# A change to a kernel

A Trainium2 kernel in Tile for eight cores. Each change is traced through the code before it is run; then its result is given, and at the end why.

## The reference

~~~python
import numpy as np
import jax
import jax.numpy as jnp
def _softmax(x, axis=-1):
    return jax.nn.softmax(x, axis=axis)
def _gelu(x):
    return jax.nn.gelu(x, approximate=True)
def _silu(x):
    return jax.nn.silu(x)
def _sigmoid(x):
    return jax.nn.sigmoid(x)
def _layernorm(x, axis=-1, eps=1e-05):
    m = jnp.mean(x, axis=axis, keepdims=True)
    v = jnp.var(x, axis=axis, keepdims=True)
    return (x - m) / jnp.sqrt(v + eps)
def _scatter_add(tgt, idx, src, axis=0):
    return tgt.at[idx].add(src)
def _segment_sum(src, seg, n):
    return jax.ops.segment_sum(src, seg, n)
kernel_name = 'mk_seq_postln_d1_jaxref_r8_f42381'
def setup_float32(seed: int=0):
    np.random.seed(seed)
    _w = jnp.asarray
    def _L0_attn_setup():
        import jax, jax.numpy as jnp
        import numpy as np
        HIDDEN = 512
        NUM_HEADS = 32
        HEAD_DIM = HIDDEN // NUM_HEADS
        def _fp8_roundtrip(x):
            return x.astype(jnp.float8_e4m3fn).astype(jnp.float32)
        key = jax.random.key(0)
        ks = jax.random.split(key, 10)
        B, S = (2, 512)
        hidden_states = jax.random.normal(ks[0], (B, S, HIDDEN), dtype=jnp.float32)
        scale = 0.02
        def lin(kw, kb):
            w = jax.random.normal(kw, (HIDDEN, HIDDEN), dtype=jnp.float32) * scale
            b = jax.random.normal(kb, (HIDDEN,), dtype=jnp.float32) * scale
            return (w, b)
        wq, bq = lin(ks[1], ks[2])
        wk, bk = lin(ks[3], ks[4])
        wv, bv = lin(ks[5], ks[6])
        wl, bl = lin(ks[7], ks[8])
        wq, bq = (_fp8_roundtrip(wq), _fp8_roundtrip(bq))
        wk, bk = (_fp8_roundtrip(wk), _fp8_roundtrip(bk))
        wv, bv = (_fp8_roundtrip(wv), _fp8_roundtrip(bv))
        return {'hidden_states': hidden_states, 'wq': wq, 'bq': bq, 'wk': wk, 'bk': bk, 'wv': wv, 'bv': bv, 'wl': wl, 'bl': bl}
    _L0_attn_in = _L0_attn_setup()
    def _L0_ffn_setup():
        import jax, jax.numpy as jnp
        import numpy as np
        NF4_CODE = jnp.array([-1.0, -0.6961928009986877, -0.5250730514526367, -0.39491748809814453, -0.28444138169288635, -0.18477343022823334, -0.09105003625154495, 0.0, 0.07958029955625534, 0.16093020141124725, 0.24611230194568634, 0.33791524171829224, 0.44070982933044434, 0.5626170039176941, 0.7229568362236023, 1.0], dtype=jnp.float32)
        BLOCKSIZE = 64
        def nf4_quant_dequant(w):
            shape = w.shape
            flat = w.reshape(-1, BLOCKSIZE)
            absmax = jnp.max(jnp.abs(flat), axis=1, keepdims=True)
            normalized = flat / jnp.where(absmax == 0, 1.0, absmax)
            bounds = (NF4_CODE[:-1] + NF4_CODE[1:]) * 0.5
            idx = jnp.searchsorted(bounds, normalized)
            return (NF4_CODE[idx] * absmax).reshape(shape)
        key = jax.random.key(0)
        k1, k2, k3, kx = jax.random.split(key, 4)
        D, H = (512, 1376)
        scale = 0.02
        w1 = jax.random.normal(k1, (H, D), jnp.float32) * scale
        w2 = jax.random.normal(k2, (H, D), jnp.float32) * scale
        w3 = jax.random.normal(k3, (D, H), jnp.float32) * scale
        x = jax.random.normal(kx, (2, 256, D), jnp.float32)
        return {'x': x, 'w1': w1, 'w2': w2, 'w3': w3}
    _L0_ffn_in = _L0_ffn_setup()
    _d = {'L0_attn_hidden_states': _L0_attn_in['hidden_states'], 'L0_attn_wq': _L0_attn_in['wq'], 'L0_attn_bq': _L0_attn_in['bq'], 'L0_attn_wk': _L0_attn_in['wk'], 'L0_attn_bk': _L0_attn_in['bk'], 'L0_attn_wv': _L0_attn_in['wv'], 'L0_attn_bv': _L0_attn_in['bv'], 'L0_attn_wl': _L0_attn_in['wl'], 'L0_attn_bl': _L0_attn_in['bl'], 'L0_ffn_w1': _L0_ffn_in['w1'], 'L0_ffn_w2': _L0_ffn_in['w2'], 'L0_ffn_w3': _L0_ffn_in['w3']}
    _x0 = _d['L0_attn_hidden_states']
    _d['L0_attn_hidden_states'] = jax.random.normal(jax.random.fold_in(jax.random.key(0), 1), (4, 512, 512), dtype=_x0.dtype)
    del _x0
    return _d
def reference_float32(L0_attn_hidden_states, L0_attn_wq, L0_attn_bq, L0_attn_wk, L0_attn_bk, L0_attn_wv, L0_attn_bv, L0_attn_wl, L0_attn_bl, L0_ffn_w1, L0_ffn_w2, L0_ffn_w3):
    def _L0_attn_ref(hidden_states, wq, bq, wk, bk, wv, bv, wl, bl):
        import jax, jax.numpy as jnp
        import numpy as np
        HIDDEN = 512
        NUM_HEADS = 32
        HEAD_DIM = HIDDEN // NUM_HEADS
        def _fp8_roundtrip(x):
            return x.astype(jnp.float8_e4m3fn).astype(jnp.float32)
        B, S, E = hidden_states.shape
        H, D = (NUM_HEADS, HEAD_DIM)
        q = (hidden_states @ wq.T + bq).reshape(B, S, H, D)
        k = (hidden_states @ wk.T + bk).reshape(B, S, H, D)
        v = (hidden_states @ wv.T + bv).reshape(B, S, H, D)
        latent = hidden_states @ wl.T + bl
        scores = jnp.einsum('bshd,bstd->bsht', q, k) / np.sqrt(D).astype(np.float32)
        probs = jax.nn.softmax(scores, axis=-1)
        context = jnp.einsum('bsht,bstd->bshd', probs, v).reshape(B, S, E)
        return context
    def _L0_ffn_ref(x, w1, w2, w3):
        import jax, jax.numpy as jnp
        import numpy as np
        NF4_CODE = jnp.array([-1.0, -0.6961928009986877, -0.5250730514526367, -0.39491748809814453, -0.28444138169288635, -0.18477343022823334, -0.09105003625154495, 0.0, 0.07958029955625534, 0.16093020141124725, 0.24611230194568634, 0.33791524171829224, 0.44070982933044434, 0.5626170039176941, 0.7229568362236023, 1.0], dtype=jnp.float32)
        BLOCKSIZE = 64
        def nf4_quant_dequant(w):
            shape = w.shape
            flat = w.reshape(-1, BLOCKSIZE)
            absmax = jnp.max(jnp.abs(flat), axis=1, keepdims=True)
            normalized = flat / jnp.where(absmax == 0, 1.0, absmax)
            bounds = (NF4_CODE[:-1] + NF4_CODE[1:]) * 0.5
            idx = jnp.searchsorted(bounds, normalized)
            return (NF4_CODE[idx] * absmax).reshape(shape)
        dq1 = nf4_quant_dequant(w1)
        dq2 = nf4_quant_dequant(w2)
        dq3 = nf4_quant_dequant(w3)
        gate = jnp.einsum('bsd,hd->bsh', x, dq1)
        up = jnp.einsum('bsd,hd->bsh', x, dq2)
        h = jax.nn.silu(gate) * up
        return jnp.einsum('bsh,dh->bsd', h, dq3)
    x = L0_attn_hidden_states
    x = _layernorm(x + _L0_attn_ref(x, L0_attn_wq, L0_attn_bq, L0_attn_wk, L0_attn_bk, L0_attn_wv, L0_attn_bv, L0_attn_wl, L0_attn_bl), axis=-1)
    x = _layernorm(x + _L0_ffn_ref(x, L0_ffn_w1, L0_ffn_w2, L0_ffn_w3), axis=-1)
    return x
_drawn_inputs = setup_float32
def setup_float32(seed=0):
    import zlib
    import numpy as np
    out = dict(_drawn_inputs(seed))
    spreads = {}
    factors = {'L0_attn_wq': 3.195,
     'L0_attn_bq': 8.0,
     'L0_attn_wk': 2.993,
     'L0_attn_bk': 8.0,
     'L0_attn_bv': 8.0}
    for name, (base, spread) in spreads.items():
        noise = np.random.default_rng([zlib.crc32(name.encode()), seed]).standard_normal(out[name].shape)
        drawn = base * np.exp(spread * noise) if base else spread * noise
        out[name] = jnp.asarray(drawn.astype(out[name].dtype))
    for name, factor in factors.items():
        out[name] = (out[name] * factor).astype(out[name].dtype)
    return out
def setup_inputs():
    return {k: jnp.asarray(v).astype(jnp.bfloat16) for k, v in setup_float32(0).items()}
def reference(**inputs):
    out = reference_float32(**{k: v.astype(jnp.float32) for k, v in inputs.items()})
    return jax.tree.map(lambda v: v.astype(jnp.bfloat16), out)
~~~

## The kernel

This version passes the check below.

~~~python
import numpy as np
from concourse import mybir
from concourse.libnrt import PhysicalAddress, get_dma_mask_from_physical, logical_to_physical_core_id
from concourse.masks import make_identity
bf = mybir.dt.bfloat16
f32 = mybir.dt.float32
i16 = mybir.dt.int16
A = mybir.AluOpType
F = mybir.ActivationFunctionType
X = mybir.AxisListType.X
NF4 = np.array([-1.0, -0.6961928009986877, -0.5250730514526367, -0.39491748809814453,
                -0.28444138169288635, -0.18477343022823334, -0.09105003625154495, 0.0,
                0.07958029955625534, 0.16093020141124725, 0.24611230194568634,
                0.33791524171829224, 0.44070982933044434, 0.5626170039176941,
                0.7229568362236023, 1.0], dtype=np.float32)
BOUNDS = (NF4[:-1] + NF4[1:]) * np.float32(0.5)
KEY = 32767.0
GROUPS = [list(range(8))]
ACT_A = (3, 6, 9, 12)
ACT_B = (0, 3, 5, 7, 9, 11, 14)
def _bf16(v):
    u = np.array(v, np.float32).view(np.uint32)
    u = (u + 0x7FFF + ((u >> 16) & 1)) & 0xFFFF0000
    return float(u.astype(np.uint32).view(np.float32))
def _steps():
    out = [None] * 15
    at = 0.0
    for k in range(7, 15):
        d = _bf16(float(NF4[k + 1]) - at)
        at += d
        out[k] = (float(BOUNDS[k]) * KEY, A.is_gt, d)
    at = 0.0
    for k in range(6, -1, -1):
        d = _bf16(float(NF4[k]) - at)
        at += d
        out[k] = (float(BOUNDS[k]) * KEY, A.is_le, d)
    return out
def input_shard_spec():
    a = ("core_a", "core_b", "hbm")
    return {
        "L0_attn_hidden_states": (("core_a", "core_b"), "hbm", None),
        "L0_ffn_w1": (None, a),
        "L0_ffn_w2": (None, a),
        "L0_ffn_w3": (a, None),
    }
def kernel(tc, ins, outs):
    nc = tc.nc
    E = mybir.EngineType
    with tc.sbuf_pool(name="cst", bufs=1) as cst, tc.sbuf_pool(name="wk", bufs=2) as wk, \
            tc.sbuf_pool(name="stp", bufs=11) as stp, tc.psum_pool(name="pp", bufs=1) as pp, \
            tc.manual_schedule(engines={E.PE, E.Activation, E.DVE, E.Pool, E.SP}):
        _body(tc, ins, outs, cst, wk, stp, pp)
def _body(tc, ins, outs, cst, wk, stp, pp):
    nc = tc.nc
    E = mybir.EngineType
    V, S, P, T = nc.vector, nc.scalar, nc.gpsimd, nc.tensor
    x = ins["L0_attn_hidden_states"].rearrange("a s c -> (a s) c")
    w1, w2, w3 = ins["L0_ffn_w1"], ins["L0_ffn_w2"], ins["L0_ffn_w3"]
    out = outs[0].rearrange("a s c -> (a s) c")
    steps = _steps()
    def banks(b, n, name, dt=f32):
        return pp.tile([128, n, 512 if dt == f32 else 1024], dt, name=name, offset=2048 * b)
    warm = cst.tile([128, 512], bf, name="warm")
    V.memset(warm[:], 0.0)
    act0 = cst.tile([128, 1], f32, name="act0")
    wa = cst.tile([128, 2, 11, 64], bf, name="wa")
    for i, w in enumerate((w1, w2)):
        nc.sync.dma_start(out=wa[0:125, i, :, :], in_=w[0:1375, :].rearrange("(p t) c -> p t c", t=11))
        nc.scalar.dma_start(out=wa[125:128, i, :, :], in_=w[1375:1376, :].unsqueeze(0).broadcast_to([3, 11, 64]))
    S.activation(act0[:], warm[:, 0:1], F.Exp)
    xT = cst.tile([128, 4, 256], bf, name="xT")
    wqkvT = [cst.tile([128, 4, 512], bf, name=f"w{n}T") for n in "qkv"]
    nc.sync.dma_start_transpose(wqkvT[0][:], ins["L0_attn_wq"][:, :])
    nc.sync.dma_start_transpose(xT[:], x)
    nc.sync.dma_start_transpose(wqkvT[1][:], ins["L0_attn_wk"][:, :])
    nc.sync.dma_start_transpose(wqkvT[2][:], ins["L0_attn_wv"][:, :])
    wb = cst.tile([128, 26, 32], bf, name="wb")
    V.memset(wb[:], 0.0)
    w3f = w3.rearrange("d h -> (d h)").rearrange("(r f) -> r f", f=2752)
    wbf = wb[:].rearrange("p b c -> p (b c)")
    nc.sync.dma_start(out=wbf[0:32, 32:800], in_=w3f[:, 0:768])
    nc.sync.dma_start(out=wbf[32:64, 0:832], in_=w3f[:, 1344:2176])
    nc.sync.dma_start(out=wbf[64:96, 32:672], in_=w3f[:, 768:1408])
    nc.sync.dma_start(out=wbf[96:128, 0:640], in_=w3f[:, 2112:2752])
    xtok = cst.tile([128, 2, 512], bf, name="xtok")
    nc.sync.dma_start(out=xtok[:], in_=x.rearrange("(t p) c -> p t c", p=128))
    ident = cst.tile([128, 128], bf, name="ident")
    make_identity(nc, ident[:])
    bias = cst.tile([128, 3, 512], bf, name="bias")
    for i, n in enumerate("qkv"):
        src = ins[f"L0_attn_b{n}"].rearrange("(a n) -> a n", a=1)
        u = (0, 64, 0)[i]
        nc.gpsimd.dma_start(out=bias[u:u + 33:32, i, :], in_=src.broadcast_to([2, 512]))
    one0 = cst.tile([128, 128], bf, name="one0")
    V.memset(one0[:], 1.0)
    eps = cst.tile([128, 1], f32, name="eps")
    V.memset(eps[:], 1e-5)
    nhalf = cst.tile([128, 1], f32, name="nhalf")
    V.memset(nhalf[:], -0.5)
    thr = cst.tile([128, 15], f32, name="thr")
    scaled = {}
    for k in sorted(set(ACT_A) | set(ACT_B)):
        V.memset(thr[:, k:k + 1], -steps[k][0])
        scaled[k] = cst.tile([128, 128], bf, name=f"sc{k}")
        V.tensor_scalar(scaled[k][:], ident[:], abs(steps[k][2]) * 0.5, None, op0=A.mult)
    base = {name: sum(steps[k][2] * 0.5 for k in ks) for name, ks in (("a", ACT_A), ("b", ACT_B))}
    basea = cst.tile([128, 1], f32, name="basea")
    V.memset(basea[:], base["a"])
    qd = cst.tile([128, 16, 32, 2], bf, name="qd")
    kd = []
    for t in range(2):
        z = cst.tile([128, 16, 32, 2], bf, name=f"kd{t}")
        P.memset(z[:, :, 16 - 16 * t:32 - 16 * t, :].rearrange("p a d b -> p a (d b)"), 0.0)
        kd.append(z)
    v2, v2z = [], []
    for t in range(2):
        z = cst.tile([128, 32, 18], bf, name=f"v2{t}")
        P.memset(z[:, :, 16:18], 1.0)
        v2.append(z)
        v2z.append(cst.tile([128, 32, 4, 18], bf, name=f"v2z{t}"))
    P.memset(v2z[0][:].rearrange("p j c d -> p (j c d)").bitcast(f32), 0.0)
    class Dequant:
        def __init__(self, name, keyf, width, act, matmuls, pool):
            self.name, self.keyf, self.width, self.mm, self.pool = name, keyf, width, matmuls, pool
            self.dve = [k for k in range(15) if k not in act]
            self.act = list(act)
            self.left = 15
            self.begun = None
            self.n = 0
            self.todo = []
        def _acc(self, src, eye):
            self.mm(src, eye, self.n == 0, self.n == self.left - 1)
            self.n += 1
        def step(self, n=1):
            for _ in range(n):
                k = self.dve.pop(0)
                th, op, d = steps[k]
                src = self.pool.tile([128, self.width], bf, name="step" + self.name)
                V.tensor_scalar(src[:], self.keyf, th, d, op0=op, op1=A.mult)
                self.todo.append((src, ident))
        def pool_step(self):
            th, op, d = steps[self.dve.pop(0)]
            src = self.pool.tile([128, self.width], bf, name="step" + self.name)
            self.todo.append((src, ident))
            def half(i):
                c = slice(self.width // 2 * i, self.width // 2 * (i + 1))
                P.tensor_scalar(src[:, c], self.keyf[:, c], th, d, op0=op, op1=A.mult)
            half(0)
            return lambda: half(1)
        def sign(self):
            k = self.act.pop(0)
            src = self.pool.tile([128, self.width], bf, name="step" + self.name)
            S.activation(src[:], self.keyf, F.Sign, bias=thr[:, k:k + 1])
            self.todo.append((src, scaled[k]))
        def sign_half(self):
            if not self.begun:
                k = self.act.pop(0)
                self.begun = (k, self.pool.tile([128, self.width], bf, name="step" + self.name))
                c = slice(0, self.width // 2)
                k, src = self.begun
            else:
                k, src = self.begun
                self.begun = None
                self.todo.append((src, scaled[k]))
                c = slice(self.width // 2, self.width)
            S.activation(src[:, c], self.keyf[:, c], F.Sign, bias=thr[:, k:k + 1])
        def sum(self, n=1):
            for _ in range(n):
                self._acc(*self.todo.pop(0))
    W12 = cst.tile([128, 8, 1376], bf, name="W12")
    W3T = cst.tile([128, 8, 11, 64], bf, name="W3T")
    every = [cst.tile([128, 8, n], bf, name=f"every{i}") for i, n in enumerate((512, 256, 256))]
    pieces = [(1, slice(a, b), h, 1 + h) for a, b, h in ((0, 64, 0), (64, 128, 0), (0, 64, 1), (64, 128, 1))]
    ama = cst.tile([128, 12, 2], bf, name="ama")
    V.memset(ama[:, 11, :], 0.0)
    keya = cst.tile([128, 11, 2, 64], i16, name="keya")
    rca = cst.tile([128, 11, 2], f32, name="rca")
    for w in range(2):
        V.tensor_reduce(ama[:, 0:11, w], wa[:, w], axis=X, op=A.max, apply_absolute_value=True)
    V.tensor_scalar(rca[:], ama[:, 0:11, :], 1.2e-38, None, op0=A.max)
    V.reciprocal(rca[:], rca[:])
    rck = cst.tile([128, 11], f32, name="rck")
    V.tensor_scalar(rck[:], rca[:, :, 1], KEY, None, op0=A.mult)
    P.tensor_tensor(out=keya[:, 0:7, 1, :], in0=wa[:, 1, 0:7], in1=rck[:, 0:7].unsqueeze(2).broadcast_to([128, 7, 64]),
                    op=A.mult)
    for w, t0 in ((0, 0), (1, 7)):
        V.scalar_tensor_tensor(keya[:, t0:11, w, :], wa[:, w, t0:11], KEY,
                               rca[:, t0:11, w].unsqueeze(2).broadcast_to([128, 11 - t0, 64]), op0=A.mult, op1=A.mult)
    xTp = cst.tile([128, 4, 2, 4, 32], bf, name="xTp")
    for n in range(4):
        P.tensor_copy(xTp[:, n], xT[:, n, :].rearrange("p (t j c) -> p t c j", t=2, c=4))
    P.memset(v2z[1][:].rearrange("p j c d -> p (j c d)").bitcast(f32), 0.0)
    for e in every:
        P.memset(e[:, 1:8, :].rearrange("p r f -> p (r f)").bitcast(f32), 0.0)
    D = [banks(i, 1, f"Da{i}")[:, 0] for i in range(4)]
    def mm_a(src, eye, start, stop):
        for j in range(4):
            n = 384 if j < 3 else 256
            for i in range(4):
                p = slice(32 * i, 32 * i + 32)
                T.matmul(D[i][32 * j:32 * j + 32, 0:n], lhsT=eye[p, p], rhs=src[p, 384 * j:384 * j + n],
                         start=start, stop=stop)
    x1s, x1T = [None, None], cst.tile([128, 2, 8, 128], bf, name="x1T")
    def scale_of(st, act=False):
        mv = wk.tile([128, 2], f32, name="mv")
        V.bn_aggr(mv[:], st[:])
        if act:
            rs = wk.tile([128, 1], f32, name="rs")
            S.activation(rs[:], mv[:, 1:2], F.Abs_reciprocal_sqrt, bias=eps[:])
            return mv, rs
        ve = wk.tile([128, 1], f32, name="ve")
        V.tensor_scalar(ve[:], mv[:, 1:2], 1e-5, None, op0=A.add)
        rs = wk.tile([128, 1], f32, name="rs")
        P.tensor_tensor(out=rs[:], in0=ve[:], in1=nhalf[:], op=A.pow)
        return mv, rs
    def layernorm(r, o):
        st = wk.tile([128, 6], f32, name="st")
        V.bn_stats(st[:], r)
        mv, rs = scale_of(st)
        def normalize(act):
            if not act:
                for c in (slice(0, 256), slice(256, 512)):
                    V.tensor_scalar(o[:, c], r[:, c], mv[:, 0:1], rs[:], op0=A.subtract, op1=A.mult)
                return
            nm = wk.tile([128, 1], f32, name="nm")
            V.tensor_scalar(nm[:], mv[:, 0:1], rs[:], -1.0, op0=A.mult, op1=A.mult)
            S.activation(o, r, F.Identity, scale=rs[:], bias=nm[:])
        return normalize
    qT = cst.tile([128, 32, 32], bf, name="qT")
    kz = cst.tile([128, 2, 32, 32], bf, name="kz")
    def turn(dst, src):
        V.transpose(dst.rearrange("p j h -> p (j h)").bitcast(f32).rearrange("p (j a) -> p a j", a=16),
                    src[:].rearrange("p a d b -> p (a d b)").bitcast(f32).rearrange("p (a d) -> p a d", a=16))
    def proj_bias(jobs):
        for ps, n, u in jobs:
            T.matmul(ps, lhsT=one0[u:u + 1, :], rhs=bias[u:u + 1, n, :], start=True, stop=False)
    def proj(ps, n, t):
        for c in range(4):
            l = xT[:, c, 128 * t:128 * t + 128] if n < 2 else xTp[:, c, t].rearrange("p c j -> p (c j)")
            T.matmul(ps, lhsT=l, rhs=wqkvT[n][:, c, :], start=False, stop=(c == 3))
    def evict_qk(ps, z, t):
        S.copy(z[:, :, 16 * t:16 * t + 16, :].rearrange("p a d b -> p a b d"),
               ps.rearrange("p (a b d) -> p a b d", a=16, b=2))
    def evict_v(ps, t):
        vt = wk.tile([128, 512], bf, name="vt")
        S.copy(vt[:], ps)
        return vt
    def turn_v(vt, t):
        V.transpose(v2[t][:].rearrange("p j d -> p (j d)").bitcast(f32).rearrange("p (j d) -> p d j", d=9)[:, 0:8, :],
                    vt[:].bitcast(f32).rearrange("p (t d) -> p d t", d=8))
    def spread_v(t):
        for c in range(4):
            cs = slice(32 * c, 32 * c + 32)
            P.tensor_copy(v2z[t][cs, :, c, :].bitcast(f32), v2[t][cs, :, :].bitcast(f32))
    def scores(sc, groups):
        for m in range(8):
            for c in range(4):
                for g in groups:
                    gs = slice(32 * g, 32 * g + 32)
                    o = sc[g][32 * c:32 * c + 32].rearrange("p (t m s) -> p t m s", t=2, m=8)
                    T.matmul(o[:, :, m, :], lhsT=qT[gs, 4 * m + c, :],
                             rhs=kz[gs, :, 4 * m + c, :], start=(m == 0), stop=False, skip_group_check=True)
    class Attention:
        def __init__(self, t, sc):
            self.t = t
            self.pr = wk.tile([128, 16, 32, 2], bf, name="pr")
            self.mx = [wk.tile([128, 8], bf, name=f"mx{g}") for g in range(4)]
            self.sv = [sc[g][:, 256 * t:256 * t + 256].rearrange("p (m s) -> p m s", s=32) for g in range(4)]
        def rowmax(self, gs=range(4)):
            for g in gs:
                V.tensor_reduce(self.mx[g][:], self.sv[g], axis=X, op=A.max, negate=True)
        def submax(self, gs=range(4)):
            for g in gs:
                T.matmul(self.sv[g], lhsT=ident[:], rhs=self.mx[g][:].unsqueeze(2).broadcast_to([128, 8, 32]),
                         start=False, stop=True, skip_group_check=True)
        def exp(self, gs=range(4)):
            for g in gs:
                S.activation(self.pr[:, 4 * g:4 * g + 4].rearrange("p a s b -> p a b s"),
                             self.sv[g].rearrange("p (a b) s -> p a b s", b=2), F.Exp, scale=0.25)
        def turn_p(self, gs=range(4)):
            if gs[0] == 0:
                self.pT = wk.tile([128, 16, 32, 2], bf, name="pT")
            js = slice(4 * gs[0], 4 * gs[-1] + 4)
            V.transpose(self.pT[:, js].rearrange("p a t b -> p (a t b)").bitcast(f32),
                        self.pr[:, js].rearrange("p a t b -> p (a t b)").bitcast(f32))
        def context(self, most, last):
            self.cx = ((0, 28, most), (28, 32, last))
            for m in range(8):
                for g in range(4):
                    j = 8 * g + m
                    o = most[:, 72 * m:72 * m + 72] if m < 7 else last
                    T.matmul(o[32 * g:32 * g + 32, :], lhsT=self.pT[:, j // 2, :, j % 2],
                             rhs=v2z[self.t][:, j, :, :].rearrange("p c d -> p (c d)"),
                             start=(m in (0, 7)), stop=True, skip_group_check=True)
        def normalize(self):
            rc = wk.tile([128, 32], f32, name="rcs")
            cn = wk.tile([128, 32, 16], bf, name="cn")
            cv = [(slice(a, b), c.rearrange("p (m d) -> p m d", d=18)) for a, b, c in self.cx]
            for k, c in cv:
                V.reciprocal(rc[:, k], c[:, :, 16])
            for k, c in cv:
                V.tensor_tensor(out=cn[:, k], in0=c[:, :, 0:16],
                                in1=rc[:, k].unsqueeze(2).broadcast_to([128, k.stop - k.start, 16]), op=A.mult)
            self.ct = wk.tile([128, 512], bf, name="ct")
            V.transpose(self.ct[:].bitcast(f32).rearrange("p (h d) -> p d h", d=8),
                        cn[:].rearrange("p m d -> p (m d)").bitcast(f32).rearrange("p (j d) -> p d j", d=8))
        def residual(self, b, between=lambda: None):
            t = self.t
            self.r = banks(b, 1, f"res{t}")[:, 0]
            T.matmul(self.r, lhsT=ident[:], rhs=xtok[:, t, :], start=True, stop=False)
            between()
            T.matmul(self.r, lhsT=ident[:], rhs=self.ct[:], start=False, stop=True)
        def residual_pool(self):
            r = cst.tile([128, 512], f32, name="rpool")
            P.tensor_tensor(out=r[:], in0=xtok[:, self.t, :], in1=self.ct[:], op=A.add)
            self.r = r[:]
        def norm(self):
            x1s[self.t] = cst.tile([128, 512], bf, name=f"x1{self.t}")
            self.fin = layernorm(self.r, x1s[self.t][:])
        def turn_x(self, b=0, first=None):
            t = self.t
            for i, copy in enumerate((S.copy, V.tensor_copy)):
                pt = (first if first is not None and i == 0 else banks(b + i, 1, f"ptx{t}{i}", bf)[:, 0, 0:512]).rearrange("p (q k) -> p q k", q=4)
                for q in range(4):
                    for u in range(2):
                        c = 64 * (4 * i + q)
                        T.transpose(pt[64 * u:64 * u + 64, q, :], x1s[t][:, c:c + 64], ident[:])
                copy(x1T[:, t, 4 * i:4 * i + 4], pt)
    hTs = [cst.tile([128, 11, 128], bf, name=f"hT{t}") for t in range(2)]
    HT = ((0, 4), (4, 8), (8, 11), (10, 11))
    def up_mm(t, n, b):
        h0, h1 = HT[n]
        gu = banks(b, 2, f"gu{t}{n}")
        def part(h):
            m = 128 if h < 10 else 96
            cols = slice(128 * (h - h0), 128 * (h - h0) + 128)
            for q in range(8):
                for u in range(2):
                    us = slice(64 * u, 64 * u + 64)
                    T.matmul(gu[0:m, u, cols], lhsT=W12[us, q, 128 * h:128 * h + m], rhs=x1T[us, t, q, :],
                             start=(q == 0), stop=(q == 7))
        return gu, part
    def up_all(t, n, b):
        gu, part = up_mm(t, n, b)
        for h in range(*HT[n]):
            part(h)
        return gu
    def up_act(t, n, gu, only=None):
        h0, h1 = HT[n]
        for a, b2, m in only or (((h0, h1, 128),) if h1 < 11 else ((h0, 10, 128), (10, 11, 96))):
            cs = slice(128 * (a - h0), 128 * (b2 - h0))
            sg = wk.tile([128, 512], bf, name="sg")
            S.activation(sg[0:m, cs], gu[0:m, 0, cs], F.Silu)
            V.tensor_tensor(out=hTs[t][0:m, a:b2, :].rearrange("p h k -> p (h k)"), in0=sg[0:m, cs],
                            in1=gu[0:m, 1, cs], op=A.mult)
    def up_silu(t, n, gu):
        sg = wk.tile([128, 512], bf, name="sg")
        S.activation(sg[:], gu[:, 0, :], F.Silu)
        return sg
    def up_mult(t, n, gu, sg):
        h0, h1 = HT[n]
        V.tensor_tensor(out=hTs[t][:, h0:h1, :].rearrange("p h k -> p (h k)"), in0=sg[:], in1=gu[:, 1, :], op=A.mult)
    def down(t, bs):
        n = 512 // len(bs)
        y = [cst.tile([128, n], bf, name=f"y{t}{i}") for i in range(len(bs))]
        st = wk.tile([128, len(bs), 6], f32, name=f"st{t}")
        po = []
        for i, b in enumerate(bs):
            c = slice(n * i, n * i + n)
            p = banks(b, 1, f"po{t}{i}")[:, 0, 0:n]
            last = t == 1 and i == len(bs) - 1
            if last:
                T.matmul(p, lhsT=ident[:], rhs=x1s[t][:, c], start=True, stop=False)
            for h in range(11):
                m = 128 if h < 10 else 96
                rhs = W3T[0:m, 8 * i // len(bs):8 * (i + 1) // len(bs), h, :]
                T.matmul(p, lhsT=hTs[t][0:m, h, :], rhs=rhs, start=h == 0 and not last, stop=(h == 10))
            if not last:
                r = wk.tile([128, 512], f32, name="rsum")
                V.tensor_tensor(out=r[:, 0:n], in0=p, in1=x1s[t][:, c], op=A.add)
                p = r[:, 0:n]
            po.append(p)
            V.bn_stats(st[:, i, :], p)
        mv, rs = scale_of(st, act=t == 1)
        for i in range(len(bs)):
            V.tensor_scalar(y[i][:], po[i], mv[:, 0:1], rs[:], op0=A.subtract, op1=A.mult)
        return y
    qa = Dequant("a", keya[:].rearrange("p t w c -> p (t w c)"), 1408, ACT_A, mm_a, stp)
    warmup = banks(7, 1, "warmup")[:, 0]
    for _ in range(48):
        T.matmul(warmup[:, 0:144], lhsT=warm[:, 0:128], rhs=warm[:, 0:144], start=True, stop=True)
    ps = [banks(4 + i, 1, f"qk{i}")[:, 0] for i in range(4)]
    proj_bias([(ps[i], i // 2, 32 * i) for i in range(4)])
    for j in range(4):
        for i in range(4):
            p = slice(32 * i, 32 * i + 32)
            T.matmul(D[i][32 * j:32 * j + 32, 384:390], lhsT=ident[p, p],
                     rhs=ama[p, 3 * j:3 * j + 3, :].rearrange("p t w -> p (t w)"), start=True, stop=True)
            if j == 3:
                T.matmul(D[i][96:128, 256:384], lhsT=warm[p, 0:32], rhs=warm[p, 0:128], start=True, stop=True)
    amx = cst.tile([128, 4, 6], bf, name="amx")
    for i in range(4):
        S.copy(amx[:, i, :], D[i][:, 384:390])
    qa.step(2)
    qa.sign()
    qa.step(4)
    proj(ps[0], 0, 0)
    proj(ps[1], 0, 1)
    evict_qk(ps[0], qd, 0)
    evict_qk(ps[1], qd, 1)
    qa.sum(3)
    qa.sign()
    turn(qT[:], qd)
    qa.step(2)
    proj(ps[2], 1, 0)
    qa.sum(7)
    proj(ps[3], 1, 1)
    evict_qk(ps[2], kd[0], 0)
    turn(kz[:, 0], kd[0])
    qa.step(1)
    qa.sign()
    evict_qk(ps[3], kd[1], 1)
    halves = cst.tile([128, 26], bf, name="halves")
    V.tensor_reduce(halves[:], wb[:], axis=X, op=A.max, apply_absolute_value=True)
    amb = cst.tile([128, 26], bf, name="amb")
    V.memset(amb[:], 0.0)
    for i in range(4):
        p = slice(32 * i, 32 * i + 32)
        o, n = (1, 12) if i % 2 == 0 else (0, 13)
        hv = halves[p, o:o + 2 * n].rearrange("p (k j) -> p k j", j=2)
        V.tensor_tensor(out=amb[p, o:o + 2 * n].rearrange("p (k j) -> p k j", j=2),
                        in0=hv[:, :, 0].unsqueeze(2).broadcast_to([32, n, 2]),
                        in1=hv[:, :, 1].unsqueeze(2).broadcast_to([32, n, 2]), op=A.max)
    turn(kz[:, 1], kd[1])
    rcb = cst.tile([128, 26], f32, name="rcb")
    V.tensor_scalar(rcb[:], amb[:], 1.2e-38, None, op0=A.max)
    V.reciprocal(rcb[:], rcb[:])
    amrb = cst.tile([128, 26, 32], bf, name="amrb")
    P.tensor_copy(amrb[:], amb[:].unsqueeze(2).broadcast_to([128, 26, 32]))
    wbn = cst.tile([128, 26, 32], f32, name="wbn")
    P.tensor_tensor(out=wbn[:], in0=wb[:], in1=rcb[:].unsqueeze(2).broadcast_to([128, 26, 32]), op=A.mult)
    qa.sign_half()
    pv = [banks(b, 1, f"v{t}")[:, 0] for t, b in ((0, 4), (1, 7))]
    proj_bias([(pv[0], 2, 0)])
    vt = []
    proj(pv[0], 2, 0)
    vt.append(evict_v(pv[0], 0))
    qa.sign_half()
    proj_bias([(pv[1], 2, 32)])
    proj(pv[1], 2, 1)
    vt.append(evict_v(pv[1], 1))
    qa.step(2)
    sc = [banks(4 + g, 1, f"sc{g}")[:, 0] for g in range(4)]
    scores(sc, (0, 1, 2))
    qa.sum(2)
    scores(sc, (3,))
    a0, a1 = Attention(0, sc), Attention(1, sc)
    turn_v(vt[0], 0)
    spread_v(0)
    keyb = cst.tile([128, 26, 32], i16, name="keyb")
    S.activation(keyb[:].rearrange("p b c -> p (b c)"), wbn[:].rearrange("p b c -> p (b c)"), F.Copy, scale=KEY)
    a0.rowmax()
    a0.submax((0, 1))
    qa.sum(3)
    WIN = [(0, n) for n in range(6)] + [(1, n) for n in range(5)]
    def mm_b(src, eye, start, stop):
        for n in range(6):
            for a in range(2):
                if (a, n) in WIN:
                    p = slice(64 * a, 64 * a + 64)
                    T.matmul(D3[:, a, 64 * n:64 * n + 64], lhsT=src[p, 32 + 128 * n:160 + 128 * n],
                             rhs=eye[p, p], start=start and n == 0, stop=stop, skip_group_check=True)
    qb = Dequant("b", keyb[:].rearrange("p b c -> p (b c)"), 832, ACT_B, mm_b, stp)
    a0.submax((2, 3))
    a0.exp()
    with tc.collective(replica_groups=GROUPS, shared_outs=[W12[:], W3T[:]] + [e[:] for e in every], sems=8) as cc:
        def broadcast(dst, src, n):
            inc = cc.remote_dma_broadcast_einops(dst, src, remote_sem=cc.sems[n], repeat="R p f -> S p R f")
            return lambda: cc.wait_inc(cc.sems[n], inc, acquire=[dst])
        def to_first(jobs):
            for arm in tc.SwitchCoreId([E.Pool]):
                r = arm.logical % 8
                phys = [logical_to_physical_core_id(arm.logical - r + k, arm.node_id_4, trn_type="TRN2") for k in range(8)]
                mask = [get_dma_mask_from_physical(p, phys[0]) for p in phys]
                pa = PhysicalAddress.from_phys(phys[0], node_id=arm.node_id_4)
                for n, e, p, y in jobs:
                    if r:
                        cc.remote_dma(every[e][p, r, :], y[p, :], remote_sem=cc.sems[n], pid=pa.pnc,
                                      routing_id=pa.rid, dma_engine_mask=mask[r])
                    else:
                        cc.wait_inc(cc.sems[n], sum(bin(m).count("1") for m in mask[1:]), acquire=[every[e][p, :, :]])
        m12 = cst.tile([128, 1408], bf, name="m12")
        dq = cst.tile([128, 4, 3, 128], bf, name="dq")
        def scale_a(i):
            V.scalar_tensor_tensor(dq[:, i].rearrange("p t (w c) -> p (t w) c", w=2),
                                   D[i][:, 0:384].rearrange("p (b c) -> p b c", c=64), base["a"],
                                   amx[:, i, :].unsqueeze(2).broadcast_to([128, 6, 64]), op0=A.add, op1=A.mult)
        def scale_a_split(i):
            sh = cst.tile([128, 384], f32, name="sh")
            S.activation(sh[:], D[i][:, 0:384], F.Identity, bias=basea[:])
            P.tensor_tensor(out=dq[:, i].rearrange("p t (w c) -> p (t w) c", w=2),
                            in0=sh[:].rearrange("p (b c) -> p b c", c=64),
                            in1=amx[:, i, :].unsqueeze(2).broadcast_to([128, 6, 64]), op=A.mult)
        def gather_a(e):
            pt = (zero[:, 0:384].bitcast(bf) if e == 0 else banks(2, 1, "pta1", bf)[:, 0, 0:768]).rearrange("p (i j t q) -> p i t j q", i=2, j=4, t=3)
            for i in range(2):
                for t in range(3):
                    T.transpose(pt[:, i, t], dq[:, 2 * e + i, t, :], ident[:])
            S.copy(m12[:, 704 * e:704 * e + 704].rearrange("p (i q u) -> p i u q", i=2, u=11),
                   pt.rearrange("p i t j q -> p i j t q").rearrange("p i j t q -> p i (j t) q")[:, :, 0:11, :])
            n = 704 if e == 0 else 672
            return broadcast(W12[:, :, 704 * e:704 * e + n], m12[:, 704 * e:704 * e + n], e)
        scale_a(0)
        scale_a(1)
        a0.turn_p((0, 1))
        zero = banks(0, 1, "zero")[:, 0]
        def spin(k, n):
            for _ in range(k):
                T.matmul(zero[:, 0:n], lhsT=warm[:, 0:128], rhs=warm[:, 0:n], start=True, stop=True)
        scale_a_split(3)
        g = [gather_a(0)]
        more = qb.pool_step()
        qb.sign()
        a0.turn_p((2, 3))
        scale_a(2)
        a0.context(banks(1, 1, "cx0")[:, 0, 0:504], banks(3, 1, "cl0")[:, 0, 0:72])
        a0.normalize()
        g.append(gather_a(1))
        more()
        for w in g:
            w()
        a1.rowmax((0, 1))
        D3 = banks(2, 2, "Db")
        qb.sign()
        qb.sign()
        spin(18, 4)
        a0.residual(1, lambda: spin(10, 4))
        a1.submax((0, 1))
        pmb = zero[:, 0:384].bitcast(bf)
        for n in range(6):
            T.transpose(pmb[:, 128 * n:128 * n + 128], amrb[:].rearrange("p b c -> p (b c)")[:, 32 + 128 * n:160 + 128 * n],
                        ident[:])
        amTb = cst.tile([128, 12, 64], bf, name="amTb")
        qb.sum(4)
        a1.exp((0, 1))
        a0.norm()
        S.copy(amTb[:].rearrange("p (a n) d -> p a n d", a=2), pmb.rearrange("p (n a d) -> p a n d", a=2, d=64))
        qb.sign()
        a1.rowmax((2, 3))
        a0.fin(False)
        turn_v(vt[1], 1)
        spread_v(1)
        a0.turn_x(first=zero[:, 0:256].bitcast(bf))
        a1.submax((2, 3))
        a1.exp((2, 3))
        qb.step(2)
        a1.turn_p()
        qb.sign()
        qb.sign()
        qb.step(4)
        g00, up = up_mm(0, 0, 4)
        up(0)
        up(1)
        up(2)
        a1.context(sc[2][:, 0:504], sc[3][:, 0:72])
        up(3)
        qb.sum(7)
        a1.normalize()
        qb.sign()
        qb.step(1)
        a1.residual_pool()
        g01, up = up_mm(0, 1, 0)
        qb.sum(4)
        up(4)
        m3 = cst.tile([128, 11, 64], bf, name="m3")
        def scale_b(a):
            k0, k1 = ((0, 6), (6, 11))[a]
            for q in range(2):
                V.scalar_tensor_tensor(m3[:, k0:k1, q::2],
                                       D3[:, a, 0:64 * (k1 - k0)].rearrange("p (k b r) -> p b k r", b=2, r=32)[:, q], base["b"],
                                       amTb[:, k0:k1, 32 * q:32 * q + 32], op0=A.add, op1=A.mult)
        scale_b(0)
        a1.norm()
        scale_b(1)
        sg00 = up_silu(0, 0, g00)
        a1.fin(True)
        broadcast(W3T[:].rearrange("p r t d -> p r (t d)"), m3[:].rearrange("p t d -> p (t d)"), 2)()
        up_mult(0, 0, g00, sg00)
        up(5)
        up(6)
        up(7)
        up_act(0, 1, g01)
        g02, up = up_mm(0, 2, 6)
        up(8)
        up(9)
        a1.turn_x(4)
        up(10)
        up_act(0, 2, g02)
        u0 = up_all(1, 0, 0)
        up_act(1, 0, u0)
        (y0,) = down(0, (2,))
        to_first([(3, 0, slice(0, 128), y0)])
        u1 = up_all(1, 1, 4)
        up_act(1, 1, u1)
        u2, up = up_mm(1, 2, 6)
        up(8)
        up(9)
        up_act(1, 2, u2, only=((8, 10, 128),))
        u3, up = up_mm(1, 3, 0)
        up(10)
        up_act(1, 3, u3, only=((10, 11, 96),))
        S.activation(act0[:], eps[:], F.Abs_reciprocal_sqrt)
        y1 = down(1, (3, 2))
        to_first([(4 + i, e, p, y1[h]) for i, (_, p, h, e) in enumerate(pieces)])
    ov = out.rearrange("(r t p) c -> p r t c", p=128, t=2)
    nc.sync.dma_start(out=ov[:, 0, 0, :], in_=y0[:])
    nc.sync.dma_start(out=ov[:, 1:8, 0, :], in_=every[0][:, 1:8, :])
    for i in range(2):
        nc.scalar.dma_start(out=ov[:, 0, 1, 256 * i:256 * i + 256], in_=y1[i][:])
    for i, (t, p, h, e) in enumerate(pieces):
        (nc.sync, nc.scalar)[i % 2].dma_start(out=ov[p, 1:8, t, 256 * h:256 * h + 256], in_=every[e][p, 1:8, :])
~~~

## The check

Each version is built for the chip and then run in the instruction-level simulator with its race detector on. The run must end, and the outputs must be finite and agree with the reference within bounds. A version can fail by a data race, a semaphore race, a deadlock, NaN or inf, wrong values, a read of memory that it has not written, or a refusal by the build. The simulator fills memory that was never written with NaN and refuses most reads of bytes that still belong to an earlier tile. Tile gives a tile its slot at its first write; tiles of one tag take their slots in the order in which the code first writes them, while other ready work may be reordered; a deadlock over slots is found when the kernel is built. The race detector takes semaphore waits and drains, with what follows from them, as order. Queue order serves between TensorE's matmuls and transposes, except in the row-tile case below; on another engine it does not order a compute instruction's write after an earlier compute instruction's read, whatever the distance. It also counts as data races, when nothing orders them, two engines on one PSUM bank and 32-partition quadrant, reads included; two matmuls from different row tiles of one tiling mode into one bank and quadrant; and two Pool instructions in which different Q7 cores both read or both write the same 16 partitions, the cores being counted from each operand's start partition. A wait on an engine's compute instruction covers its earlier compute instructions. Most reads of SBUF or PSUM bytes last written under another tensor's name are refused, padding included.

## Change 1, to the kernel above

~~~diff
--- before.py
+++ after.py
@@ -91,6 +91,8 @@
         src = ins[f"L0_attn_b{n}"].rearrange("(a n) -> a n", a=1)
         u = (0, 64, 0)[i]
         nc.gpsimd.dma_start(out=bias[u:u + 33:32, i, :], in_=src.broadcast_to([2, 512]))
+    biasv = cst.tile([128, 512], bf, name="biasv")
+    nc.gpsimd.dma_start(out=biasv[:], in_=ins["L0_attn_bv"].rearrange("(a n) -> a n", a=1).broadcast_to([128, 512]))
     one0 = cst.tile([128, 128], bf, name="one0")
     V.memset(one0[:], 1.0)
     eps = cst.tile([128, 1], f32, name="eps")
@@ -237,7 +239,7 @@
     def proj(ps, n, t):
         for c in range(4):
             l = xT[:, c, 128 * t:128 * t + 128] if n < 2 else xTp[:, c, t].rearrange("p c j -> p (c j)")
-            T.matmul(ps, lhsT=l, rhs=wqkvT[n][:, c, :], start=False, stop=(c == 3))
+            T.matmul(ps, lhsT=l, rhs=wqkvT[n][:, c, :], start=(n == 2 and c == 0), stop=(c == 3))
     def evict_qk(ps, z, t):
         S.copy(z[:, :, 16 * t:16 * t + 16, :].rearrange("p a d b -> p a b d"),
                ps.rearrange("p (a b d) -> p a b d", a=16, b=2))
@@ -253,9 +255,9 @@
             cs = slice(32 * c, 32 * c + 32)
             P.tensor_copy(v2z[t][cs, :, c, :].bitcast(f32), v2[t][cs, :, :].bitcast(f32))
     def scores(sc, groups):
-        for m in range(8):
-            for c in range(4):
-                for g in groups:
+        for g in groups:
+            for m in range(8):
+                for c in range(4):
                     gs = slice(32 * g, 32 * g + 32)
                     o = sc[g][32 * c:32 * c + 32].rearrange("p (t m s) -> p t m s", t=2, m=8)
                     T.matmul(o[:, :, m, :], lhsT=qT[gs, 4 * m + c, :],
@@ -308,11 +310,15 @@
             t = self.t
             self.r = banks(b, 1, f"res{t}")[:, 0]
             T.matmul(self.r, lhsT=ident[:], rhs=xtok[:, t, :], start=True, stop=False)
+            T.matmul(self.r, lhsT=one0[0:1, :], rhs=bias[0:1, 2, :], start=False, stop=False)
             between()
             T.matmul(self.r, lhsT=ident[:], rhs=self.ct[:], start=False, stop=True)
+        def add_bias(self):
+            self.xb = cst.tile([128, 512], f32, name="xb")
+            P.tensor_tensor(out=self.xb[:], in0=xtok[:, self.t, :], in1=biasv[:], op=A.add)
         def residual_pool(self):
-            r = cst.tile([128, 512], f32, name="rpool")
-            P.tensor_tensor(out=r[:], in0=xtok[:, self.t, :], in1=self.ct[:], op=A.add)
+            r = self.xb
+            P.tensor_tensor(out=r[:], in0=self.xb[:], in1=self.ct[:], op=A.add)
             self.r = r[:]
         def norm(self):
             x1s[self.t] = cst.tile([128, 512], bf, name=f"x1{self.t}")
@@ -441,12 +447,10 @@
     P.tensor_tensor(out=wbn[:], in0=wb[:], in1=rcb[:].unsqueeze(2).broadcast_to([128, 26, 32]), op=A.mult)
     qa.sign_half()
     pv = [banks(b, 1, f"v{t}")[:, 0] for t, b in ((0, 4), (1, 7))]
-    proj_bias([(pv[0], 2, 0)])
     vt = []
     proj(pv[0], 2, 0)
     vt.append(evict_v(pv[0], 0))
     qa.sign_half()
-    proj_bias([(pv[1], 2, 32)])
     proj(pv[1], 2, 1)
     vt.append(evict_v(pv[1], 1))
     qa.step(2)
@@ -455,11 +459,10 @@
     qa.sum(2)
     scores(sc, (3,))
     a0, a1 = Attention(0, sc), Attention(1, sc)
+    keyb = cst.tile([128, 26, 32], i16, name="keyb")
+    a0.rowmax()
     turn_v(vt[0], 0)
     spread_v(0)
-    keyb = cst.tile([128, 26, 32], i16, name="keyb")
-    S.activation(keyb[:].rearrange("p b c -> p (b c)"), wbn[:].rearrange("p b c -> p (b c)"), F.Copy, scale=KEY)
-    a0.rowmax()
     a0.submax((0, 1))
     qa.sum(3)
     WIN = [(0, n) for n in range(6)] + [(1, n) for n in range(5)]
@@ -519,6 +522,7 @@
                 T.matmul(zero[:, 0:n], lhsT=warm[:, 0:128], rhs=warm[:, 0:n], start=True, stop=True)
         scale_a_split(3)
         g = [gather_a(0)]
+        S.activation(keyb[:].rearrange("p b c -> p (b c)"), wbn[:].rearrange("p b c -> p (b c)"), F.Copy, scale=KEY)
         more = qb.pool_step()
         qb.sign()
         a0.turn_p((2, 3))
@@ -550,6 +554,7 @@
         a0.fin(False)
         turn_v(vt[1], 1)
         spread_v(1)
+        a1.add_bias()
         a0.turn_x(first=zero[:, 0:256].bitcast(bf))
         a1.submax((2, 3))
         a1.exp((2, 3))
~~~

### Trace

1. The diff, in order.
- New `biasv`, [128, 512] bf16 in `cst`, filled by a gpsimd DMA.
- `proj`: `start` becomes true for `n == 2 and c == 0`; PSUM banks 4 and 7.
- `scores`: the loop over `g` moves outside `m` and `c`; banks 4 to 7.
- `residual`: a K=1 matmul into bank 1, reading `one0[0:1]` and `bias[0:1, 2]`.
- `add_bias`: new f32 tile `xb` on Pool. `residual_pool` adds in place into `xb`, and `rpool` goes.
- Two `proj_bias` calls for v are removed.
- `a0.rowmax()` moves ahead of `turn_v` and `spread_v(0)`; the `keyb` activation moves after `gather_a(0)`.
- `a1.add_bias()` is called after `spread_v(1)`.

2. Algebra. V now lacks bv. `normalize` divides by `c[:, :, 16]`, the sum of probabilities from the ones in `v2[..., 16:18]`, so the context without bias plus bv equals the reference context. Is bv in the right channel order where it is added? `ct` is added directly to `xtok`, which is token by natural channel. `biasv` and `bias[0:1, 2, :]` are the raw vector in that order. Token half 0 gets it by matmul in `a0.residual(1, ...)`, half 1 by `a1.add_bias()`. Each half gets it exactly once.

3. `biasv`. The source is [1, 512] broadcast to [128, 512], bf16 to bf16, with a repeated source and each destination element named once. The Trainium skill's DMA page allows a repeated source. The first reader is `add_bias` on Pool; Tile makes it wait for the DMA. `bias[0:1, 2, :]` is written because `u = 0` for i=2 gives partitions 0 and 32.

4. Space must be added, because the total is near the limit of about 208 KiB per partition. Slots are padded to 32 bytes.
- `cst` through `v2z`: 45,632. `W12` 22,016, `W3T` 11,264 and `every` 16,384 bring 95,296.
- `ama`, `keya`, `rca`, `rck`, `xTp`, `x1T`, `qT`, `kz`, `hT`: 20,960, so 116,256.
- `amx` through `rcb` 320, `amrb` 1,664, `wbn` 3,328, `keyb` 1,664, `m12` 2,816, `dq` 3,072, `sh` 1,536, `amTb` 1,536, `rpool` 2,048, `m3` 1,408, `x1` 2,048, `y` 2,048: 139,744.
- `wk` at two slots: 21,504. `stp`: 11 × (2,816 + 1,664) = 49,280.
The old total is 210,528. `xb` replaces `rpool` at 2,048, and `biasv` adds 1,024: 211,552. That leaves about 1,200 bytes.

5. `proj` for v. The first trip, c=0, has start=True on a K=128, M=128, N=512 matmul, covering the whole bank and all four quadrants; c=1 to 3 accumulate, and c=3 stops. For n of 0 or 1, `start` stays False and `proj_bias` still opens the group. Do stale values survive? Bank 4 held `qk0` and bank 7 `qk3`; `first_mm` overwrites every element. The evictions `evict_qk(ps[0], ...)` and `evict_qk(ps[3], ...)` precede in code, and Tile holds the new tiles on those reads. The removed `proj_bias` calls carried no explicit waits.

6. `scores`. For g=0, m=0, c=0..3, each matmul starts its own quadrant of bank 4 and clears that quadrant's bits. For m=1..7 the bits of the new columns are clear, so they are overwritten. A middle trip (g=1, m=4, c=2) writes quadrant 2 of bank 5 from rows 32 to 63. The last (g=3, m=7, c=3) is on bank 7. Within a (g, c) pair the m order is unchanged. Could two row tiles meet in one bank? The row tile is g and the bank is 4+g, so each bank receives only one row tile here. The interleaved `qa.sum(2)` maps row i to bank i, 0 to 3. `submax` later uses K=128 with the bits set, and adds.

7. `residual`. The bank 1 sequence is `ident` with start=True, then K=1 with start=False, `spin(10, 4)` into bank 0, then `ident` against `ct`. The bits are all set by the first matmul, so the bias adds. Is this a race between row tiles? The K=1 operand sits in the row group at 0 with a smaller row tile, while `ident` spans all 128 rows, so they are not different row tiles of one tiling mode. TensorE queue order serves, and the Trainium skill's TensorE page states that matmuls start and complete in program order. `spin` starts in another bank, so it does not clear bank 1. Both operands of the K=1 matmul start at partition 0.

8. DVE order. `a0.rowmax()` now waits for all scores before `turn_v(vt[0], 0)`. Could the scores wait for `turn_v`? They need `qT`, `kz` and the evictions of banks 4 and 7; none needs `v2[0]`. `qa.sum(2)` lies between the two score calls and consumes step tiles, whose writers stand before `rowmax` on DVE or on Activation. `v2z[0]` is first needed by `a0.context`, much later. No cycle.

9. `keyb`. `qb` takes `keyb[:]` as an access pattern before any write, but reads nothing. Activation runs the `sh` activation, the `m12` copy, the `keyb` write, then `qb.sign`. The first reader is `half(0)` in `qb.pool_step()`, traced after the write. Pool runs the `dq` product for i=3, then the broadcast, then `half(0)`. Activation's copy needs transposes, which need that earlier Pool product, not `half(0)`. The order is acyclic. `wbn` has its own slot, so reading it later meets no new owner.

10. `add_bias` and `residual_pool`. The first writes `xb` from bf16 inputs in SBUF, and the second reads `xb` f32 and `ct` bf16 and writes `xb`. No PSUM operand appears, and mixed dtypes are legal in the same way as `wbn` from `wb` and `rcb`. The in-place add has identical patterns, and core k keeps the same 16 partitions in both instructions. Tile tracks the read after write. `self.xb` is set at `a1.add_bias()`, before `a1.residual_pool()`. `a1.norm()` reads the result on DVE afterwards.

11. Pool neighbours. `spread_v(1)` has operands starting at 32c, so cores 0 and 1 serve partitions 32 to 63 for c=1. `add_bias` starts at 0, so cores 2 and 3 serve them. Does the rule on differing cores strike? The copies touch `v2[1]` and `v2z[1]`; `add_bias` touches `xtok`, `biasv` and `xb`. No bytes are shared. If the rule ignored addresses, `wbn` (cores 2 and 3) before `spread_v(0)` (cores 0 and 1) would be a pair with no data dependency to order it in the passing kernel: `turn_v(vt[0], 0)` awaits only `vt` and `v2`, never `wbn`. A reading by partition alone therefore contradicts the known pass unless the builder orders such pairs, and then it orders this one too. Some doubt remains, since the detector's line is not printed.

12. `add_bias` delays the Pool queue only by its own work; later Pool work waits on `ct`, which needs DVE and PE, neither of which needs `xb` before `a1.norm`. Semaphores 0 to 6 in the collective are untouched.

13. Weighing. No certain fault was found. The riskiest access is `add_bias` directly behind the quadrant copies on Pool; no tensor is shared in `out=self.xb[:], in0=xtok[:, self.t, :], in1=biasv[:]`, and it stands with less certainty than the rest. Space, with about 1,200 bytes left, comes next. The forecast is a pass.

Verdict before the run: it passes the check (chance of passing: 79 in 100).

### Result

The version gave wrong values.

~~~text
AssertionError: relative error 1.744028e-01 > 2e-2
assert 0.17440280343811138 < 0.02
~~~

## Trying a fix

The message reports relative error 0.1744 against 2e-2: finite, wrong values. Step 2 treats bv as a constant of the softmax, but `bsht,bstd->bshd` attends over the 32 heads of one token. With weights p[h,t] the bias term is the sum over t of p[h,t]*bv[16t+d], a mixture of 32 different slices; row sums of 1 do not turn it into bv[16h+d]. The change dropped both v `proj_bias` calls and added unmixed bv through `bias[0:1, 2, :]` in `residual` and `biasv` in `add_bias`, so both token halves are wrong. A repair can put bv into v before `turn_v` and remove both late additions. `evict_v` serves both halves, accepts `biasv` directly, and keeps the bias matmuls for v out of the projection with `start` at c=0.

~~~diff
--- before.py
+++ after.py
@@ -246,5 +246,5 @@
     def evict_v(ps, t):
         vt = wk.tile([128, 512], bf, name="vt")
-        S.copy(vt[:], ps)
+        V.tensor_tensor(out=vt[:], in0=ps, in1=biasv[:], op=A.add)
         return vt
     def turn_v(vt, t):
@@ -311,13 +311,9 @@
             self.r = banks(b, 1, f"res{t}")[:, 0]
             T.matmul(self.r, lhsT=ident[:], rhs=xtok[:, t, :], start=True, stop=False)
-            T.matmul(self.r, lhsT=one0[0:1, :], rhs=bias[0:1, 2, :], start=False, stop=False)
             between()
             T.matmul(self.r, lhsT=ident[:], rhs=self.ct[:], start=False, stop=True)
-        def add_bias(self):
-            self.xb = cst.tile([128, 512], f32, name="xb")
-            P.tensor_tensor(out=self.xb[:], in0=xtok[:, self.t, :], in1=biasv[:], op=A.add)
         def residual_pool(self):
-            r = self.xb
-            P.tensor_tensor(out=r[:], in0=self.xb[:], in1=self.ct[:], op=A.add)
+            r = cst.tile([128, 512], f32, name="rpool")
+            P.tensor_tensor(out=r[:], in0=xtok[:, self.t, :], in1=self.ct[:], op=A.add)
             self.r = r[:]
         def norm(self):
@@ -555,5 +551,4 @@
         turn_v(vt[1], 1)
         spread_v(1)
-        a1.add_bias()
         a0.turn_x(first=zero[:, 0:256].bitcast(bf))
         a1.submax((2, 3))
~~~

Every v row gets bv once, in fp32, before rounding to bf16 and before the head mixing, so the context matches the reference. `biasv` is identical on all partitions, so the permuted tokens of `xTp` do not matter. `rpool` replaces `xb` at equal size. The new risk is the eviction on DVE: it waits for PE, whose projections need no later DVE work, and the scores follow it. A fault hidden in the reordered `scores` or `keyb` is less likely. Chance of passing: 90 in 100.

The patched version was refused by the build.

~~~text
(TensorTensor: I-207)Source Kernel "test_kernel:timed_kernel"File "kernel.py",line 186 [ERROR] [NCC_EBIR028] Integer TensorTensor operation mult requires matching dtypes for all operands, got in0=bfloat16 in1=float32 out=int16 - All operands of an integer TensorTensor operation on Pool must have the same dtype. Shift operations are the exception where in1 (shift amount) must be uint32.
~~~

### A second try, on top of the first

The build refuses the version, so this run neither confirms nor refutes the bv repair; no values were printed. A second fault shows, in a line that neither the change nor the first try touched. I-207 is a Pool TensorTensor mult with in0=bfloat16, in1=float32, out=int16. Only one printed call has these operands: `P.tensor_tensor` with `wa`, `rck` and `keya[:, 0:7, 1, :]`. Its integer output makes it an integer operation, which needs one dtype throughout. That the starting kernel passed with this line stays unexplained by the message; likely the wrong values stopped the earlier run first. A repair must form these seven keys without that mix. The neighbouring `V.scalar_tensor_tensor` already makes the other keys, so it takes `t0` 0 for w=1 too. The other printed Pool TensorTensor calls write f32 or bf16.

~~~diff
--- before.py
+++ after.py
@@ -182,9 +182,5 @@
     V.tensor_scalar(rca[:], ama[:, 0:11, :], 1.2e-38, None, op0=A.max)
     V.reciprocal(rca[:], rca[:])
-    rck = cst.tile([128, 11], f32, name="rck")
-    V.tensor_scalar(rck[:], rca[:, :, 1], KEY, None, op0=A.mult)
-    P.tensor_tensor(out=keya[:, 0:7, 1, :], in0=wa[:, 1, 0:7], in1=rck[:, 0:7].unsqueeze(2).broadcast_to([128, 7, 64]),
-                    op=A.mult)
-    for w, t0 in ((0, 0), (1, 7)):
+    for w, t0 in ((0, 0), (1, 0)):
         V.scalar_tensor_tensor(keya[:, t0:11, w, :], wa[:, w, t0:11], KEY,
                                rca[:, t0:11, w].unsqueeze(2).broadcast_to([128, 11 - t0, 64]), op0=A.mult, op1=A.mult)
~~~

With the Pool product gone, no printed Pool TensorTensor has an integer output. The wider DVE call has the same form as the w=0 call, with `t0` 0, and computes the same product up to rounding. `rck` had no other reader, so space falls by 64 bytes. All starts stay at partition 0 and no wait is added. Left open are the values after the bv repair, its race freedom, and any further refusal that the first error hid. Chance of passing: 82 in 100.

The patched version passed the check.

The pass confirms that bv added in `evict_v` gives values within bounds, and that the refused keys are cured by forming them on DVE; the patched version was not run on a chip. The patch cures both faults. It gives up ScalarE's copy of v and Pool's share of the keys, both now DVE work, and the late bias sums. The first try alone was refused by the build before any values were printed, and the second try's hunk was not run without the first. The loop over "qkv" still loads a v slice of `bias` that nothing reads; "qk" would do.

## Why change 1 failed

A bias may move past a weighted sum only if it is constant over the summed index. The reference's contraction `jnp.einsum('bsht,bstd->bshd', probs, v)` sums over t, a head of the same token. Before the change, the two v `proj_bias` calls opened each v group with bv, so every head's slice was mixed with its own weight. The raw vector added afterwards agrees in general only if bv is equal in every head, or the probabilities select t = h. A chip would compute the same wrong function.

The second rule comes from the build's message: on Pool, an integer TensorTensor other than a shift takes one dtype for all operands, so a bf16 by f32 product may not be written there as int16. That line stands in the starting kernel, which is stated to pass. The runs do not show why it was refused only after the first try. The second try's guess that wrong values stopped the earlier run first has no support, since the check is stated to build each version before it runs it.

The trace in hindsight. Step 2 went wrong: "so the context without bias plus bv equals the reference context". It checked normalisation, channel order and that each half gets the vector once, but assumed bv was the same for every summed element, as in attention over tokens. The kernel itself shows otherwise: `context` contracts `pT` with `v2z`, whose rows hold heads. Trying two heads with unlike biases would have refuted the step.

Step 13 then named `add_bias` as the riskiest access only for Pool ordering, with space next, and missed its value. Step 11 argued from disjoint bytes and the known pass, though the check's Pool rule speaks of partitions; the patched version has no `add_bias`, so its pass does not settle that argument.

Two other steps slip without bearing on this failure. Step 9 says that the transposes before the `m12` copy need the Pool product for i=3; `gather_a(0)` transposes `dq[:, 0]` and `dq[:, 1]`, which `scale_a` writes on DVE, and the product for i=3 feeds `gather_a(1)`. The order is still acyclic. Step 12 counts semaphores 0 to 6, but the four `pieces` use 4 to 7, so all eight of `sems=8` are in use.

The trace did not examine the `keya` product on Pool, which the change leaves alone and the build later refused.

To carry over. When a change moves a value bias from before a softmax-weighted sum to after it, read the reference's contraction index and check that the bias is constant along it; weights that sum to one are not enough.
